# Four stacked image layers: selective scans, spectral polynomial layer, line scans

A Trainium2 kernel in Tile, and a series of changes to it. Each change is traced through the code, then its result is given.

The kernel runs `ss2d`, `spectral`, `lines` and `ss2d` in turn over a batch of images, passing whole images between layers through DRAM tiles. In the scan layers, `scans` walks blocks of up to 480 positions. ScalarE makes decay factors in PSUM, VectorE runs `tensor_tensor_scan`, GpSimd forms products, TensorE sums states with `wc["red"]`, and planned steps and generators slip the work of later blocks and of neighbouring images in between. `spectral` pipelines 11 bands per image through `widen`, `hidden`, `narrow` and `slim`, and steps `lower`, `heighten` and `norm` for the neighbouring images beside them. The code is traced under `tc.manual_schedule()`; Tile supplies the semaphores, and each tag's `bufs` decides how many of its tiles can live at once.

## The inputs

The reference program's inputs, by name, type and shape:

~~~text
x: float32 [8, 48, 48, 96]
L0_conv_in_proj_w: float32 [384, 96]
L0_conv_conv_w: float32 [192, 1, 3, 3]
L0_conv_conv_b: float32 [192]
L0_conv_x_proj_weight: float32 [4, 38, 192]
L0_conv_dt_projs_weight: float32 [4, 192, 6]
L0_conv_dt_projs_bias: float32 [4, 192]
L0_conv_A_logs: float32 [768, 16]
L0_conv_Ds: float32 [768]
L0_conv_out_norm_w: float32 [192]
L0_conv_out_norm_b: float32 [192]
L0_conv_out_proj_w: float32 [96, 192]
L1_conv_W1: float32 [384, 96]
L1_conv_b1: float32 [384]
L1_conv_W2: float32 [96, 384]
L1_conv_b2: float32 [96]
L1_conv_coef: float32 [384, 3]
L2_conv_in_w: float32 [4, 96, 384]
L2_conv_conv_w: float32 [4, 192, 4]
L2_conv_conv_b: float32 [4, 192]
L2_conv_xproj_w: float32 [4, 192, 38]
L2_conv_dt_w: float32 [4, 6, 192]
L2_conv_dt_b: float32 [4, 192]
L2_conv_A_log: float32 [4, 192, 16]
L2_conv_Dp: float32 [4, 192]
L2_conv_outp_w: float32 [4, 192, 96]
L2_conv_out_w: float32 [384, 96]
L2_conv_out_b: float32 [96]
L3_conv_in_proj_w: float32 [384, 96]
L3_conv_conv_w: float32 [192, 1, 3, 3]
L3_conv_conv_b: float32 [192]
L3_conv_x_proj_w: float32 [4, 38, 192]
L3_conv_dt_projs_w: float32 [4, 192, 6]
L3_conv_dt_projs_b: float32 [4, 192]
L3_conv_A_logs: float32 [768, 16]
L3_conv_Ds: float32 [768]
L3_conv_ln_g: float32 [192]
L3_conv_ln_b: float32 [192]
L3_conv_out_proj_w: float32 [96, 192]
~~~

## The kernel

This version passes the check below.

~~~python
from contextlib import ExitStack
import numpy as np
import concourse.bass as bass
import concourse.tile as tile
from concourse import mybir
from concourse._compat import with_exitstack
F32 = mybir.dt.float32
AF = mybir.ActivationFunctionType
ALU = mybir.AluOpType
PSUM = bass.MemoryType.PSUM
DRAM = bass.MemoryType.DRAM
H, W, C = 48, 48, 96
L = H * W
DH = 96
NS = 16
NK = 4
R = 6
NBC = 2 * NS + R
P = 128
SEG = 48
BLKS = [(0, 10), (10, 10), (20, 10), (30, 10), (40, 8)]
BMAX = 480
WMAX = BMAX + 1
NG = 8
ORDER = [(0, sg) for sg in range(4)] + [(1, sg) for sg in range(3, -1, -1)]
LOAD_BC = (2, 3, 6, 7)
LOAD_DD = (3, 4)
NBUF = 6
UP = 96
UG = 73
UR = 7
UCUT = (slice(0, 64), slice(64, UG))
NM = 3
FAR = 1e30
CH = 96
ON_POOL = {1: 1, 3: 2, 5: 1, 7: 2}
DIRS_SS = [(False, False), (True, False), (False, True), (True, True)]
DIRS_L2 = [(False, False), (False, True), (True, False), (True, True)]
def seq(t, col):
    if len(t.shape) == 2:
        return t.rearrange("p (h w) -> p w h" if col else "p (h w) -> p h w", w=W)
    return t.rearrange("p a (h w) -> p a w h" if col else "p a (h w) -> p a h w", w=W)
def rows(t, n):
    return t[:, :n].rearrange("p (r s) -> p r s", s=SEG)
class Block:
    def __init__(self, job, k, blk, first, last, rev):
        self.job, self.k, self.blk, self.first, self.last, self.rev = job, k, blk, first, last, rev
        self.r0, self.nr = BLKS[blk]
        self.n = self.nr * SEG
    def columns(self, restart):
        self.m = self.n + (0 if restart else 1)
        self.col = None if restart else self.n if self.rev else 0
        at = 0 if restart or self.rev else 1
        self.at = slice(at, at + self.n)
@with_exitstack
def vss_stack_kernel(ctx: ExitStack, tc: tile.TileContext, i: dict, out: bass.AP):
    nc = tc.nc
    nb = i["x"].shape[0]
    ctx.enter_context(tc.manual_schedule())
    const = ctx.enter_context(tc.tile_pool(name="const", bufs=1))
    dram = ctx.enter_context(tc.tile_pool(name="dram", bufs=1, space=DRAM))
    small = ctx.enter_context(tc.tile_pool(name="small", bufs=1))
    def images(name):
        return [dram.tile([C, L], F32, tag=f"{name}{b}", name=f"{name}{b}") for b in range(nb)]
    x1, x2, x3 = images("x1"), images("x2"), images("x3")
    def weights(pool, names):
        w = {}
        for name in names:
            shape = list(i[name].shape)
            w[name] = pool.tile(shape, F32, tag=f"w_{name}", name=f"w_{name}")
            nc.sync.dma_start(w[name], i[name])
        return w
    wc = weights(const, ("gmat", "ident", "red"))
    eps5 = const.tile([P, 1], F32, tag="eps5", name="eps5")
    nc.gpsimd.memset(eps5, 1e-5)
    ones = const.tile([DH, 1], F32, tag="ones", name="ones")
    nc.gpsimd.memset(ones, 1.0 / (2 * DH))
    mean = const.tile([DH, DH], F32, tag="mean", name="mean")
    nc.gpsimd.memset(mean, 1.0 / (2 * DH))
    def negexp(a):
        nc.scalar.activation(a, a, AF.Exp)
        nc.scalar.mul(a, a, -1.0)
    def broadcast(pool, name):
        n = i[name].shape[1]
        t = pool.tile([DH, n], F32, tag=f"w_{name}", name=f"w_{name}")
        nc.sync.dma_start(t, i[name].to_broadcast([DH, n]))
        return t
    def group_norm(x, into, psum, behind=lambda step: step()):
        got = {}
        yield from norm_scale(x, got, psum, behind)
        for r0, nr in BLKS:
            nc.scalar.activation(into(r0, nr), x[:, r0:r0 + nr, :], AF.Identity, bias=got["shift"], scale=got["rs"])
            yield
    def norm_scale(x, got, psum, behind=lambda step: step()):
        def mean_of(v):
            def run():
                got["p"] = psum()
                nc.tensor.matmul(got["p"][:C, :1], lhsT=wc["gmat"], rhs=v, start=True, stop=True)
            behind(run)
        st = small.tile([C, 6, nc.vector.BN_STATS_DIM], F32, tag="st", name="st")
        for n in range(6):
            nc.vector.bn_stats(st[:, n, :], x[:, 8 * n:8 * n + 8, :])
            if n % 2:
                yield
        mv = small.tile([C, 2], F32, tag="mv", name="mv")
        nc.vector.bn_aggr(mv, st)
        yield
        mean_of(mv[:, 0:1])
        yield
        gm = small.tile([C, 1], F32, tag="gm", name="gm")
        nc.vector.tensor_copy(gm, got["p"][:C, :1])
        dev = small.tile([C, 1], F32, tag="dev", name="dev")
        nc.vector.tensor_sub(dev, mv[:, 0:1], gm)
        nc.vector.tensor_mul(dev, dev, dev)
        nc.vector.tensor_add(dev, dev, mv[:, 1:2])
        for _ in range(7):
            yield
        mean_of(dev)
        yield
        rs = small.tile([C, 1], F32, tag="rs", name="rs", bufs=2)
        nc.scalar.activation(rs, got["p"][:C, :1], AF.Sqrt, bias=eps5[:C])
        yield
        nc.vector.reciprocal(rs, rs)
        shift = small.tile([C, 1], F32, tag="shift", name="shift", bufs=2)
        nc.vector.scalar_tensor_tensor(shift, gm, -1.0, rs, ALU.mult, ALU.mult)
        got["rs"], got["shift"] = rs, shift
        yield
    def scans(dirs, restart, a, pools, ps, stage1, opening, done, side, tail):
        blocks = [Block(job, k, blk, n == 0, n == len(BLKS) - 1, dirs[k][1])
                  for job in range(nb) for k in range(NK)
                  for n, blk in enumerate(range(len(BLKS))[::-1 if dirs[k][1] else 1])]
        for b in blocks:
            b.columns(restart)
        turns = [(b, q) for b in blocks for q in range(NG // 2)]
        nt = len(turns)
        carry = pools["carry"].tile([P, 24], F32, tag="carry", name="carry")
        zero = pools["carry"].tile([P, 6], F32, tag="zero", name="zero")
        nc.gpsimd.memset(zero, 0.0)
        dbus, das, bps, bcs, ys = {}, {}, {}, {}, {}
        later, ends = {}, []
        free = {n: 0 for n in range(NBUF)}
        def load_dd(b, half):
            t = pools["dd"].tile([P, 3 * 2 * WMAX], F32, tag="dd", name="dd")
            nc.sync.dma_start(t[:, :6 * b.m], b.dd[half].unsqueeze(1).to_broadcast([32, 4, 6 * b.m]))
            b.got[half] = t[:, :6 * b.m].rearrange("p (g t m) -> p g t m", g=3, t=2)
        def load_bc(t):
            b, slot = blocks[t // NG], t % NG
            sg = ORDER[slot][1]
            other = t - slot + NG - 1 - slot
            n = min(free, key=lambda n: free[n])
            free[n] = other
            r = pools["bc"].tile([P, 2 * BMAX], F32, tag=f"bc{n}", name=f"bc{n}")
            rows4 = b.bcd[8 * sg:8 * sg + 8, :].rearrange("(s w) n -> s (w n)", w=2)
            nc.sync.dma_start(r[:, :2 * b.n], rows4.unsqueeze(0).to_broadcast([32, 4, 2 * b.n]))
            bcs[t] = bcs[other] = r[:, :2 * b.n].rearrange("p (w n) -> p w n", w=2)
        def copy_b(t):
            if t >= NG * len(blocks):
                return
            b, slot = blocks[t // NG], t % NG
            if slot == NG // 2:
                bps[t] = bps[t - 1]
                return
            bps[t] = ps("b", 1)
            nc.scalar.copy(bps[t][:, :b.n], bcs[t][:, 0, :b.n])
        def units(tile, b, lo, hi):
            return tile[:, lo * b.m:hi * b.m].rearrange("p (u m) -> p u m", m=b.m)
        def make_dbu(t, engine):
            if t >= NG * len(blocks):
                return
            b, slot = blocks[t // NG], t % NG
            if t // 2 not in dbus:
                dbus[t // 2] = pools["dbu"].tile([P, 6 * WMAX], F32, tag="dbu", name="dbu")
            cut = 3 - ON_POOL.get(slot, 0)
            lo, hi = (0, cut) if engine is nc.vector else (cut, 3)
            if lo == hi:
                return
            o = units(dbus[t // 2], b, 3 * (slot % 2) + lo, 3 * (slot % 2) + hi)[:, :, b.at]
            du = b.got[ORDER[slot][0]][:, lo:hi, 1, b.at]
            by = bps[t][:, :b.n] if engine is nc.vector else bcs[t][:, 0, :b.n]
            engine.tensor_mul(o, du, by.unsqueeze(1).to_broadcast([P, hi - lo, b.n]))
        def bring(t):
            if t >= nt or restart:
                return
            b, q = turns[t]
            o = units(dbus[t], b, 0, 6)[:, :, b.col]
            nc.scalar.copy(o, zero if b.first else carry[:, 6 * q:6 * q + 6])
        def make_da(t, pair):
            if t >= nt:
                return
            b, q = turns[t]
            da = ps("da", 2, 1024)
            das[t, pair] = da
            for u in (2 * pair, 2 * pair + 1):
                half, sg = ORDER[2 * q + u // 3]
                ci = half * 12 + sg * 3 + u % 3
                at = (u - 2 * pair) * b.m
                nc.scalar.activation(da[:, at:at + b.m], b.got[half][:, u % 3, 0, :], AF.Exp, scale=a[:, b.k, ci:ci + 1])
        def scan(t, pair):
            b, q = turns[t]
            da = das.pop((t, pair))[:, :2 * b.m]
            db = dbus[t][:, 2 * pair * b.m:(2 * pair + 2) * b.m]
            if b.rev:
                da, db = da[:, ::-1], db[:, ::-1]
            nc.vector.tensor_tensor_scan(db, da, db, 0.0, ALU.mult, ALU.add)
        def keep(t, sub):
            b, q = turns[t]
            if b.last or restart:
                return
            last = b.at.start if b.rev else b.at.stop - 1
            nc.scalar.copy(carry[:, 6 * q + 3 * sub:6 * q + 3 * sub + 3], units(dbus[t], b, 3 * sub, 3 * sub + 3)[:, :, last])
        def make_hc(t, sub):
            b, q = turns[t]
            n = b.n
            h = units(dbus[t], b, 3 * sub, 3 * sub + 3)[:, :, b.at]
            nc.gpsimd.tensor_mul(h, h, bcs.pop(2 * t + sub)[:, 1, :n].unsqueeze(1).to_broadcast([P, 3, n]))
        def finish(at):
            while ends:
                b, half = ends.pop()
                for n, step in done(b, half, ys.pop((b, half))):
                    later.setdefault(at + n, []).append(step)
        def reduce(t, sub):
            b, q = turns[t]
            n = b.n
            half, slot = q // 2, 2 * (q % 2) + sub
            if slot == 0:
                ys[b, half] = ps("y", 1)
                lhsT, rhs = opening(b, half)
                nc.tensor.matmul(ys[b, half][:DH, :n], lhsT=lhsT, rhs=rhs, start=True, stop=False)
            y = ys[b, half]
            hc = units(dbus[t], b, 3 * sub, 3 * sub + 3)
            for g in range(3):
                nc.tensor.matmul(y[32 * g:32 * g + 32, :n], lhsT=wc["red"], rhs=hc[:, g, b.at], start=False, stop=(slot == 3))
            if slot == 3:
                ends.append((b, half))
            if sub == 1:
                dbus.pop(t)
        steps = {}
        def plan(b, at):
            b.got = {}
            sources(b, pools)
            for n, step in stage1(b).items():
                steps.setdefault(at + n, []).append(step)
        def run(t):
            for step in steps.pop(t, []):
                step()
        for n, b in enumerate(blocks[:2]):
            plan(b, NG * (n - 2))
        for t in range(-2 * NG, 0):
            run(t)
        for half in range(2):
            load_dd(blocks[0], half)
        for t in range(4):
            load_bc(t)
        for n in range(2):
            copy_b(n)
            make_dbu(n, nc.vector)
            make_dbu(n, nc.gpsimd)
        copy_b(2)
        bring(0)
        make_da(0, 0)
        beside = None
        def aside(at):
            for step in later.pop(at, []):
                step()
            nblk, slot = at // NG + 1, at % NG
            if nblk < len(blocks):
                if slot in LOAD_BC:
                    load_bc(NG * nblk + LOAD_BC.index(slot))
                if slot in LOAD_DD:
                    load_dd(blocks[nblk], LOAD_DD.index(slot))
            next(beside, None)
            run(at)
            while tail:
                tail.pop(0)()
        for t, (b, q) in enumerate(turns):
            at, nblk = 2 * t, t // (NG // 2)
            if q == 0:
                if nblk + 2 < len(blocks):
                    plan(blocks[nblk + 2], at)
                if b.k == 0 and b.first:
                    beside = side(b.job)
            scan(t, 0)
            if t > 0:
                keep(t - 1, 1)
                make_hc(t - 1, 1)
            make_dbu(at + 2, nc.vector)
            make_da(t, 1)
            make_dbu(at + 3, nc.gpsimd)
            if t > 0:
                reduce(t - 1, 0)
            scan(t, 1)
            make_da(t, 2)
            copy_b(at + 3)
            make_dbu(at + 3, nc.vector)
            aside(at)
            keep(t, 0)
            make_hc(t, 0)
            make_da(t + 1, 0)
            if t > 0:
                reduce(t - 1, 1)
            scan(t, 2)
            copy_b(at + 4)
            bring(t + 1)
            finish(at + 1)
            aside(at + 1)
            if q == NG // 2 - 1 and b.k == NK - 1 and b.last:
                for _ in beside:
                    while tail:
                        tail.pop(0)()
        keep(nt - 1, 1)
        make_hc(nt - 1, 1)
        for sub in range(2):
            reduce(nt - 1, sub)
        finish(2 * nt)
        while later:
            for step in later.pop(min(later)):
                step()
    def scan_pools(stack):
        def pool(name, bufs, **kw):
            return stack.enter_context(tc.tile_pool(name=name, bufs=bufs, **kw))
        ps = pool("ps", 1, space=PSUM)
        def psum(tag, bufs, n=512):
            return ps.tile([P, n], F32, tag=tag, name=f"ps_{tag}", bufs=bufs)
        pools = {"dd": pool("dd", 3), "bc": pool("bc", 1), "dbu": pool("dbu", 4),
                 "carry": pool("carry", 1), "dds": pool("dds", 1), "bcl": pool("bcl", 1),
                 "dr": pool("dr", 4, space=DRAM)}
        return pools, psum
    def sources(b, pools):
        b.dd = [pools["dr"].tile([32, 6 * b.m], F32, tag=f"dd{half}_{b.n}", name=f"dd{half}") for half in range(2)]
        b.bcd = pools["dr"].tile([2 * NS, b.n], F32, tag=f"bcd_{b.n}", name="bcd")
    def store_dd(b, half):
        nc.sync.dma_start(b.dd[half].rearrange("j (g m) -> g j m", g=3), b.dds[:, half, :2 * b.m])
    def sizes(b, half):
        t = b.dds[:, half]
        return [t[:, n * b.m:(n + 1) * b.m][:, b.at] for n in range(2)]
    def make_du(b, half, u):
        n = b.n
        dt, du = sizes(b, half)
        nc.gpsimd.tensor_mul(rows(du, n), rows(dt, n), u)
        if b.col is None:
            at = SEG - 1 if b.rev else 0
            nc.gpsimd.memset(rows(dt, n)[:, :, at:at + 1], FAR)
        else:
            nc.gpsimd.memset(b.dds[:, half, :2 * b.m].rearrange("p (t m) -> p t m", t=2)[:, :, b.col:b.col + 1], FAR)
    def ss2d(l, xin, xout, b0=0):
        stack = ExitStack()
        pools, ps = scan_pools(stack)
        def pool(name, bufs, **kw):
            return stack.enter_context(tc.tile_pool(name=name, bufs=bufs, **kw))
        wt, big, zp, lnp, xio = pool("wt", 1), pool("big", 3), pool("z", 1), pool("ln", 2), pool("xio", 2)
        zdr = pool("zdr", 3, space=DRAM)
        w = weights(wt, [f"{l}_{n}" for n in ("in", "cb", "xp", "dtb", "a", "d", "nw", "nb", "out")])
        dtw = wt.tile([NBC, NK, 2, DH], F32, tag="dtw", name="dtw")
        nc.sync.dma_start(dtw[2 * NS:], i[f"{l}_dtw"])
        a = w[f"{l}_a"]
        negexp(a)
        dsum = wt.tile([DH, 2], F32, tag="dsum", name="dsum")
        nc.vector.tensor_reduce(dsum, w[f"{l}_d"], mybir.AxisListType.X, ALU.add)
        dskip = wt.tile([DH, 2, DH], F32, tag="dskip", name="dskip")
        for half in range(2):
            nc.scalar.activation(dskip[:, half, :], wc["ident"], AF.Identity, scale=dsum[:, half:half + 1])
        taps = broadcast(wt, f"{l}_cw").rearrange("p (t e) -> p t e", t=9)
        nc.vector.tensor_mul(taps, taps, w[f"{l}_in"][:, :2 * DH].unsqueeze(1).to_broadcast([DH, 9, 2 * DH]))
        wnb = wt.tile([DH, 2, C], F32, tag="wnb", name="wnb")
        for half in range(2):
            nc.scalar.activation(wnb[:, half, :], w[f"{l}_out"][:, half, :], AF.Identity, scale=w[f"{l}_nb"][:, half:half + 1])
        xpad = wt.tile([C, H + 2, W + 2], F32, tag="xpad", name="xpad")
        nc.gpsimd.memset(xpad, 0.0)
        us, yss, zs = {}, {}, {}
        def side_psum():
            return ps("side", 1)
        def front(b):
            x = xpad[:, 1:1 + H, 1:1 + W]
            yield from group_norm(x, lambda r0, nr: xpad[:, 1 + r0:1 + r0 + nr, 1:1 + W], side_psum)
        def load_x(b):
            nc.sync.dma_start(xpad[:, 1:1 + H, 1:1 + W], seq(xin[b], False))
        def conv(b):
            us[b] = big.tile([DH, 2, L], F32, tag="big", name="u")
            zs[b] = zdr.tile([DH, 2, L], F32, tag="z", name="zd")
            for r0, nr in BLKS:
                n = nr * SEG
                for half in range(2):
                    pu = side_psum()
                    for slot in range(7):
                        for tap in ((0,), (1, 2), (3,), (4, 5), (6,), (7, 8), ())[slot]:
                            dy, dx = tap // 3, tap % 3
                            nc.tensor.matmul(pu[:DH, :n], lhsT=taps[:, tap, half * DH:(half + 1) * DH],
                                             rhs=xpad[:, r0 + dy:r0 + dy + nr, dx:dx + W],
                                             start=(tap == 0), stop=(tap == 8))
                        if slot == 6:
                            pz = ps("s1", 1)
                            nc.tensor.matmul(pz[:DH, :n], lhsT=w[f"{l}_in"][:, (2 + half) * DH:(3 + half) * DH],
                                             rhs=xpad[:, 1 + r0:1 + r0 + nr, 1:1 + W], start=True, stop=True)
                        yield
                    s = slice(r0 * W, r0 * W + n)
                    nc.scalar.activation(us[b][:, half, s], pu[:DH, :n], AF.Silu, bias=w[f"{l}_cb"][:, half:half + 1])
                    z = zp.tile([DH, BMAX], F32, tag="z", name="z")
                    nc.scalar.activation(z[:, :n], pz[:DH, :n], AF.Silu)
                    yield
                    nc.sync.dma_start(zs[b][:, half, s], z[:, :n])
        def post(b):
            y = yss[b]
            var = small.tile([CH, L // CH], F32, tag="var", name="var")
            for r0, nr in BLKS:
                n = nr * SEG
                s = slice(r0 * W, r0 * W + n)
                pm = side_psum()
                for half in range(2):
                    nc.tensor.matmul(pm[:DH, :n], lhsT=mean, rhs=y[:, half, s], start=(half == 0), stop=(half == 1))
                yield
                yc = y[:, :, s]
                nc.vector.tensor_sub(yc, yc, pm[:DH, :n].unsqueeze(1).to_broadcast([DH, 2, n]))
                yield
                sq = lnp.tile([DH, 2, BMAX], F32, tag="sq", name="sq", bufs=1)
                nc.scalar.activation(sq[:, :, :n], yc, AF.Square)
                yield
                pv = side_psum()
                for c in range(n // CH):
                    for half in range(2):
                        nc.tensor.matmul(pv[:CH, c:c + 1], lhsT=sq[:, half, c * CH:(c + 1) * CH], rhs=ones,
                                         start=(half == 0), stop=(half == 1))
                yield
                nc.vector.tensor_copy(var[:, r0 * W // CH:(r0 * W + n) // CH], pv[:CH, :n // CH])
                yield
            nc.scalar.activation(var, var, AF.Sqrt, bias=eps5[:CH])
            yield
            nc.vector.reciprocal(var, var)
            yield
            for r0, nr in BLKS:
                n = nr * SEG
                s = slice(r0 * W, r0 * W + n)
                z = lnp.tile([DH, 2, BMAX], F32, tag="zin", name="zin", bufs=1)
                nc.sync.dma_start(z[:, :, :n], zs[b][:, :, s])
                xi = xio.tile([C, BMAX], F32, tag="xi", name="xi")
                nc.sync.dma_start(xi[:, :n], xin[b][:, s])
                pr = side_psum()
                for c in range(n // CH):
                    at = r0 * W // CH + c
                    nc.tensor.matmul(pr[:DH, c * CH:(c + 1) * CH], lhsT=var[:, at:at + 1].to_broadcast([CH, DH]),
                                     rhs=wc["ident"], start=True, stop=True)
                yield
                for half in range(2):
                    nc.vector.scalar_tensor_tensor(y[:, half, s], y[:, half, s], w[f"{l}_nw"][:, half:half + 1], pr[:DH, :n],
                                                   ALU.mult, ALU.mult)
                yield
                nc.gpsimd.tensor_mul(y[:, :, s], y[:, :, s], z[:, :, :n])
                po = side_psum()
                for half in range(2):
                    nc.tensor.matmul(po[:C, :n], lhsT=wnb[:, half, :], rhs=z[:, half, :n], start=(half == 0), stop=False)
                yield
                for half in range(2):
                    nc.tensor.matmul(po[:C, :n], lhsT=w[f"{l}_out"][:, half, :], rhs=y[:, half, s],
                                     start=False, stop=(half == 1))
                yield
                nc.vector.tensor_add(xi[:, :n], xi[:, :n], po[:C, :n])
                yield
                nc.sync.dma_start(xout[b][:, s], xi[:, :n])
        def side(job):
            used = 0
            more = job + 1 < nb
            if more:
                load_x(job + 1)
            if job > 0:
                for _ in range(3):
                    used += 1
                    yield
                for _ in post(job - 1):
                    used += 1
                    yield
            if more:
                for _ in front(job + 1):
                    used += 1
                    yield
                while used < 10 * NG:
                    used += 1
                    yield
                yield from conv(job + 1)
        def stage1(b):
            n = b.n
            u = seq(us[b.job], dirs[b.k][0])[:, :, b.r0:b.r0 + b.nr, :]
            got = {}
            def raw(half):
                got["p"] = ps("s1", 1)
                nc.tensor.matmul(got["p"][:DH, :n], lhsT=dtw[2 * NS:, b.k, half, :], rhs=b.bcl[2 * NS:, :n],
                                 start=True, stop=True)
            def biased(half):
                nc.scalar.activation(sizes(b, half)[0], got["p"][:DH, :n], AF.Identity,
                                     bias=w[f"{l}_dtb"][:, b.k, half:half + 1])
            def s0():
                got["p"] = ps("s1", 1)
                for half in range(2):
                    nc.tensor.matmul(got["p"][:NBC, :n], lhsT=w[f"{l}_xp"][:, b.k, half, :], rhs=u[:, half],
                                     start=(half == 0), stop=(half == 1))
            def s1():
                b.bcl = pools["bcl"].tile([NBC, BMAX], F32, tag="bcl", name="bcl")
                nc.scalar.copy(b.bcl[:, :n], got["p"][:NBC, :n])
            def s3():
                nc.sync.dma_start(b.bcd, b.bcl[:2 * NS, :n])
                b.dds = pools["dds"].tile([DH, 2, 2 * WMAX], F32, tag="dds", name="dds")
                biased(0)
            def s5():
                biased(1)
                both = b.dds[:, :, b.at]
                nc.scalar.activation(both, both, AF.Softplus)
            def du(half):
                return lambda: make_du(b, half, u[:, half])
            def store(half):
                return lambda: store_dd(b, half)
            return {0: s0, 1: s1, 2: lambda: raw(0), 3: s3, 4: lambda: raw(1), 5: s5, 6: du(0), 7: du(1),
                    NG + 1: store(0), NG + 2: store(1)}
        def so_far(b, half):
            if b.job not in yss:
                yss[b.job] = big.tile([DH, 2, L], F32, tag="big", name="ysum")
            return seq(yss[b.job][:, half], dirs[b.k][0])[:, b.r0:b.r0 + b.nr, :]
        def opening(b, half):
            if b.k == 0:
                return dskip[:, half, :], us[b.job][:, half, b.r0 * W:b.r0 * W + b.n]
            return wc["ident"], so_far(b, half)
        def done(b, half, y):
            nc.scalar.copy(so_far(b, half), rows(y[:DH], b.n))
            return []
        dirs = DIRS_SS
        load_x(0)
        for _ in front(0):
            pass
        for _ in conv(0):
            pass
        scans(dirs, False, a, pools, ps, stage1, opening, done, side, [])
        for _ in post(nb - 1):
            pass
        stack.close()
    def lines(xin, xout):
        stack = ExitStack()
        pools, ps = scan_pools(stack)
        def pool(name, bufs, **kw):
            return stack.enter_context(tc.tile_pool(name=name, bufs=bufs, **kw))
        wt, xpool, up, gp = pool("wt", 1), pool("x", 2), pool("u", 3), pool("gated", 1)
        w = weights(wt, [f"l2_{n}" for n in ("inz", "cb", "xp", "dtb", "a", "d", "outb")])
        dtw = wt.tile([NBC, NK, 2, DH], F32, tag="dtw", name="dtw")
        nc.sync.dma_start(dtw[2 * NS:], i["l2_dtw"])
        a = w["l2_a"]
        negexp(a)
        taps = broadcast(wt, "l2_cw").rearrange("p (k t e) -> p k t e", k=NK, t=4)
        diag = wt.tile([DH, NK, 2, DH], F32, tag="diag", name="diag")
        wo = wt.tile([DH, NK, 2, C], F32, tag="wo", name="wo")
        wl = {}
        for name in ("l2_outpt", "l2_out", "l2_inu"):
            shape = i[name].shape
            t = pools["dbu"].tile([P, 6 * WMAX], F32, tag="dbu", name="dbu")
            t = t[:shape[0], :int(np.prod(shape[1:]))]
            nc.sync.dma_start(t, i[name].rearrange("p k h c -> p (k h c)" if len(shape) == 4 else "p k c -> p (k c)"))
            wl[name] = t.rearrange("p (k h c) -> p k h c" if len(shape) == 4 else "p (k c) -> p k c",
                                   **dict(zip("kh", shape[1:-1])))
        for k in range(NK):
            nc.vector.tensor_mul(taps[:, k], taps[:, k], wl["l2_inu"][:, k].unsqueeze(1).to_broadcast([DH, 4, 2 * DH]))
            for half in range(2):
                nc.scalar.activation(diag[:, k, half, :], wc["ident"], AF.Identity, scale=w["l2_d"][:, k, half:half + 1])
                p = ps("s1", 2)
                nc.tensor.matmul(p[:DH, :C], lhsT=wl["l2_outpt"][:, k, half, :], rhs=wl["l2_out"][:, k, :],
                                 start=True, stop=True)
                nc.scalar.copy(wo[:, k, half, :], p[:DH, :C])
        pad, step = 3, W + 3
        xpads = []
        for n in range(2):
            t = wt.tile([C, (H + 2 * pad) * step + 2 * pad], F32, tag=f"xpad{n}", name=f"xpad{n}")
            nc.gpsimd.memset(t, 0.0)
            xpads.append(t)
        xs = {}
        def shift(t, dy, dx):
            at = (pad + dy) * step + pad + dx
            return t[:, at:at + H * step].rearrange("p (h w) -> p h w", w=step)[:, :, :W]
        def load_x(b):
            xs[b] = xpool.tile([C, L], F32, tag="x", name="x")
            nc.sync.dma_start(xs[b], xin[b])
        def front(b, behind=lambda step: step()):
            xp = xpads[b % 2]
            yield from group_norm(seq(xs[b], False), lambda r0, nr: shift(xp, 0, 0)[:, r0:r0 + nr, :], lambda: ps("s1", 2),
                                  behind)
        def stage1(b):
            n = b.n
            col, rev = dirs[b.k]
            xp = xpads[b.job % 2]
            got = {}
            def shifted(off):
                v = shift(xp, off, 0).rearrange("p h w -> p w h") if col else shift(xp, 0, off)
                return v[:, b.r0:b.r0 + b.nr, :]
            def conv(half):
                def run():
                    got["u", half] = ps("s1", 2)
                    for tap in range(4):
                        off = tap - 3 if not rev else 3 - tap
                        nc.tensor.matmul(got["u", half][:DH, :n], lhsT=taps[:, b.k, tap, half * DH:(half + 1) * DH],
                                         rhs=shifted(off), start=(tap == 0), stop=(tap == 3))
                return run
            def s2():
                b.ub = up.tile([DH, 2, BMAX], F32, tag="ub", name="ub")
                for half in range(2):
                    nc.scalar.activation(b.ub[:, half, :n], got["u", half][:DH, :n], AF.Silu,
                                         bias=w["l2_cb"][:, b.k, half:half + 1])
            def s3():
                got["p"] = ps("s1", 2)
                for half in range(2):
                    nc.tensor.matmul(got["p"][:NBC, :n], lhsT=w["l2_xp"][:, b.k, half, :], rhs=b.ub[:, half, :n],
                                     start=(half == 0), stop=(half == 1))
            def s4():
                b.bcl = pools["bcl"].tile([NBC, BMAX], F32, tag="bcl", name="bcl")
                nc.scalar.copy(b.bcl[:, :n], got["p"][:NBC, :n])
            def s5():
                s4()
                for half in range(2):
                    got[half] = ps("s1", 2)
                    nc.tensor.matmul(got[half][:DH, :n], lhsT=dtw[2 * NS:, b.k, half, :], rhs=b.bcl[2 * NS:, :n],
                                     start=True, stop=True)
            def s6():
                nc.sync.dma_start(b.bcd, b.bcl[:2 * NS, :n])
                b.dds = pools["dds"].tile([DH, 2, 2 * WMAX], F32, tag="dds", name="dds")
                for half in range(2):
                    nc.scalar.activation(sizes(b, half)[0], got[half][:DH, :n], AF.Softplus,
                                         bias=w["l2_dtb"][:, b.k, half:half + 1])
            def s7():
                for half in range(2):
                    got["z", half] = ps("s1", 2)
                    nc.tensor.matmul(got["z", half][:DH, :n], lhsT=w["l2_inz"][:, b.k, half * DH:(half + 1) * DH],
                                     rhs=shifted(0), start=True, stop=True)
                make_du(b, 0, rows(b.ub[:, 0], n))
            def s8():
                b.zb = up.tile([DH, 2, BMAX], F32, tag="zb", name="zb")
                for half in range(2):
                    nc.scalar.activation(b.zb[:, half, :n], got["z", half][:DH, :n], AF.Silu)
                make_du(b, 1, rows(b.ub[:, 1], n))
            def store(half):
                return lambda: store_dd(b, half)
            return {1: conv(0), 2: conv(1), 3: s2, 4: s3, 5: s5, 6: s6, 7: s7, 8: s8,
                    NG + 1: store(0), NG + 2: store(1)}
        def opening(b, half):
            return diag[:, b.k, half, :], b.ub[:, half, :b.n]
        gated, tail = {}, []
        def done(b, half, y):
            n = b.n
            if half == 0:
                gated[b] = gp.tile([DH, 2, BMAX], F32, tag="gated", name="gated")
            nc.vector.tensor_mul(gated[b][:, half, :n], b.zb[:, half, :n], y[:DH, :n])
            if half == 0:
                return []
            got = {}
            def project():
                got["o"] = ps("s1", 2)
                t = gated.pop(b)
                for h in range(2):
                    nc.tensor.matmul(got["o"][:C, :n], lhsT=wo[:, b.k, h, :], rhs=t[:, h, :n], start=(h == 0), stop=(h == 1))
            def add():
                xv = seq(xs[b.job], dirs[b.k][0])[:, b.r0:b.r0 + b.nr, :]
                v = rows(got["o"][:C], n)
                if b.k == 0:
                    nc.vector.scalar_tensor_tensor(xv, v, w["l2_outb"], xv, ALU.add, ALU.add)
                else:
                    nc.vector.tensor_add(xv, xv, v)
                if b.k == NK - 1 and b.last:
                    nc.sync.dma_start(xout[b.job], xs[b.job])
            return [(2, project), (3, add)]
        def side(job):
            if job + 1 < nb:
                for _ in range(NG):
                    yield
                load_x(job + 1)
                for _ in range(3 * NG + 2):
                    yield
                yield from front(job + 1, tail.append)
        dirs = DIRS_L2
        load_x(0)
        for _ in front(0):
            pass
        scans(dirs, True, a, pools, ps, stage1, opening, done, side, tail)
        stack.close()
    def spectral(xin, xout):
        stack = ExitStack()
        def pool(name, bufs, **kw):
            return stack.enter_context(tc.tile_pool(name=name, bufs=bufs, **kw))
        wt, xpool, xtp, xhp, upp, zp, row, pp, dr = (
            pool("wt", 1), pool("x", 4), pool("xt", 1), pool("xh", 1), pool("up", 2), pool("z", 1), pool("row", 2),
            pool("ps", 1, space=PSUM), pool("dr", 2, space=DRAM))
        def ps(tag, bufs):
            return pp.tile([P, 512], F32, tag=tag, name=f"ps_{tag}", bufs=bufs)
        w = weights(wt, ("l1_w1", "l1_w1h", "l1_b1", "l1_w2", "l1_b2", "l1_coef", "upt", "downt"))
        coef, w2 = w["l1_coef"], w["l1_w2"]
        w2q = wt.tile([P, NM, C], F32, tag="w2q", name="w2q")
        w2l = wt.tile([P, NM, C], F32, tag="w2l", name="w2l")
        c01 = wt.tile([P, NM], F32, tag="c01", name="c01")
        nc.vector.tensor_mul(c01, coef[:, :, 1], w["l1_b1"])
        nc.vector.tensor_add(c01, c01, coef[:, :, 0])
        for m in range(NM):
            nc.vector.tensor_scalar(w2q[:, m, :], w2[:, m, :], coef[:, m, 2:3], None, ALU.mult)
            nc.vector.tensor_scalar(w2l[:, m, :], w2[:, m, :], coef[:, m, 1:2], None, ALU.mult)
        wlin = wt.tile([C, C], F32, tag="wlin", name="wlin")
        p = ps("a", 2)
        for m in range(NM):
            nc.tensor.matmul(p[:C, :C], lhsT=w["l1_w1h"][:, m, :], rhs=w2l[:, m, :], start=(m == 0), stop=(m == NM - 1))
        nc.scalar.copy(wlin, p[:C, :C])
        p = ps("a", 2)
        for m in range(NM):
            nc.tensor.matmul(p[:C, :1], lhsT=w2[:, m, :], rhs=c01[:, m:m + 1], start=(m == 0), stop=(m == NM - 1))
        bias = wt.tile([C, 1], F32, tag="bias", name="bias")
        nc.vector.tensor_add(bias, p[:C, :1], w["l1_b2"])
        bands = [(h0, min(UR, UG - h0)) for h0 in range(0, UG, UR)]
        xs, xts, norms, ups, ydd, wls = {}, {}, {}, {}, {}, {}
        def load(b):
            if b >= nb:
                return
            xs[b] = xpool.tile([C, L], F32, tag="x", name="x")
            nc.sync.dma_start(xs[b], xin[b])
            xts[b] = xtp.tile([H, C, W], F32, tag="xt", name="xt")
            nc.sync.dma_start(xts[b], xin[b].rearrange("c (h w) -> h c w", w=W))
        def heighten(b):
            if b >= nb:
                return
            xh = xhp.tile([UG, W, C], F32, tag="xh", name="xh")
            xt = xts.pop(b)
            for n, c0 in enumerate(range(0, C, 10)):
                ncs = min(10, C - c0)
                pu = ps("a", 2)
                nc.tensor.matmul(pu[:UG, :ncs * W], lhsT=w["upt"], rhs=xt[:, c0:c0 + ncs, :], start=True, stop=True)
                o = xh[:, :, c0:c0 + ncs].rearrange("p w c -> p c w")
                v = rows(pu[:UG], ncs * W)
                if n % 2:
                    nc.scalar.copy(o, v)
                else:
                    nc.vector.tensor_copy(o, v)
                yield
            d = dr.tile([UG, W, C], F32, tag="upd", name="upd")
            for s in UCUT:
                nc.sync.dma_start(d[s], xh[s])
            ups[b] = upp.tile([W, UG, C], F32, tag="up", name="up")
            nc.sync.dma_start(ups[b], d.rearrange("h w c -> w h c"))
        def norm(b):
            if b >= nb:
                return
            norms[b] = {}
            yield from norm_scale(seq(xs[b], False), norms[b], lambda: ps("a", 2))
            wl = row.tile([C, C], F32, tag="wl", name="wl", bufs=3)
            nc.scalar.activation(wl, wlin, AF.Identity, scale=norms[b]["rs"])
            p = ps("a", 2)
            nc.tensor.matmul(p[:C, :1], lhsT=wlin, rhs=norms[b]["shift"], start=True, stop=True)
            bl = row.tile([C, 1], F32, tag="bl", name="bl", bufs=3)
            nc.vector.tensor_add(bl, bias, p[:C, :1])
            wls[b] = wl, bl
            yield
        def lower(b):
            if b < 0:
                return
            z = zp.tile([UG, W, C], F32, tag="z", name="z")
            d = ydd.pop(b).rearrange("w h c -> h w c")
            for s in UCUT:
                nc.sync.dma_start(z[s], d[s])
            for _ in range(12):
                yield
            x, (wl, bl) = xs.pop(b), wls.pop(b)
            for w0 in range(0, W, 10):
                nw = min(10, W - w0)
                xv = seq(x, True)[:, w0:w0 + nw, :]
                po = ps("a", 2)
                nc.tensor.matmul(po[:C, :nw * H], lhsT=wl, rhs=xv, start=True, stop=False)
                for j in range(nw):
                    nc.tensor.matmul(po[:C, j * H:(j + 1) * H], lhsT=z[:, w0 + j, :], rhs=w["downt"],
                                     start=False, stop=(j == nw - 1))
                nc.vector.scalar_tensor_tensor(xv, rows(po[:C], nw * H), bl, xv, ALU.add, ALU.add)
                yield
            nc.sync.dma_start(xout[b], x)
        xus, hqs, yms = {}, {}, {}
        def widen(b, n):
            h0, nh = bands[n]
            px = ps("a", 2)
            for j in range(nh):
                nc.tensor.matmul(px[:C, j * UG:(j + 1) * UG], lhsT=ups[b][:, h0 + j, :], rhs=w["upt"], start=True, stop=True)
            xus[n] = row.tile([C, UR * UG], F32, tag="xu", name="xu")
            nc.vector.tensor_scalar(xus[n][:, :nh * UG], px[:C, :nh * UG], norms[b]["rs"], norms[b]["shift"], ALU.mult, ALU.add)
        def hidden(n):
            m7 = bands[n][1] * UG
            hqs[n] = row.tile([P, NM, UR * UG], F32, tag="hq", name="hq")
            xu = xus.pop(n)
            for m in range(NM):
                ph = ps("h", 3)
                nc.tensor.matmul(ph[:, :m7], lhsT=w["l1_w1"][:, m * P:(m + 1) * P], rhs=xu[:, :m7], start=True, stop=True)
                nc.scalar.activation(hqs[n][:, m, :m7], ph[:, :m7], AF.Square, bias=w["l1_b1"][:, m:m + 1])
        def narrow(n):
            nh = bands[n][1]
            hq = hqs.pop(n)
            yms[n] = row.tile([UG, UR * C], F32, tag="ym", name="ym")
            for part, j0 in enumerate(range(0, nh, 4)):
                j1 = min(nh, j0 + 4)
                py = ps("y", 3)
                for j in range(j0, j1):
                    for m in range(NM):
                        nc.tensor.matmul(py[:UG, (j - j0) * C:(j - j0 + 1) * C], lhsT=hq[:, m, j * UG:(j + 1) * UG],
                                         rhs=w2q[:, m, :], start=(m == 0), stop=(m == NM - 1))
                if part:
                    nc.scalar.copy(yms[n][:, j0 * C:j1 * C], py[:UG, :(j1 - j0) * C])
                else:
                    nc.vector.tensor_copy(yms[n][:, j0 * C:j1 * C], py[:UG, :(j1 - j0) * C])
        def slim(b, n):
            h0, nh = bands[n]
            ym = yms.pop(n)
            yd = row.tile([W, UR * C], F32, tag="yd", name="yd")
            for part, j0 in enumerate(range(0, nh, 4)):
                j1 = min(nh, j0 + 4)
                pd = ps("y", 3)
                nc.tensor.matmul(pd[:W, :(j1 - j0) * C], lhsT=w["downt"], rhs=ym[:, j0 * C:j1 * C], start=True, stop=True)
                if part:
                    nc.scalar.copy(yd[:, j0 * C:j1 * C], pd[:W, :(j1 - j0) * C])
                else:
                    nc.vector.tensor_copy(yd[:, j0 * C:j1 * C], pd[:W, :(j1 - j0) * C])
            nc.sync.dma_start(ydd[b][:, h0:h0 + nh, :], yd[:, :nh * C].rearrange("p (h c) -> p h c", c=C))
        load(0)
        for g in (heighten(0), norm(0)):
            for _ in g:
                pass
        load(1)
        last = len(bands) - 1
        for b in range(nb):
            ydd[b] = dr.tile([W, UG, C], F32, tag="ydd", name="ydd")
            beside = [lower(b - 1), heighten(b + 1), norm(b + 1)]
            for n in range(-1, last + 3):
                if n + 1 <= last:
                    widen(b, n + 1)
                if 0 <= n <= last:
                    hidden(n)
                if 1 <= n <= last + 1:
                    narrow(n - 1)
                if n >= 2:
                    slim(b, n - 2)
                for g in beside + beside:
                    next(g, None)
            for g in beside:
                for _ in g:
                    pass
            load(b + 2)
        for _ in lower(nb - 1):
            pass
        stack.close()
    ss2d("l0", i["x"], x1)
    spectral(x1, x2)
    lines(x2, x3)
    ss2d("l3", x3, out)
def _halves(a):
    a = a.reshape(*a.shape[:-1], 2, DH)
    return np.moveaxis(a, -1, 0)
def _per_chunk(a):
    a = a.reshape(NK, 2, 3, 32, 4, 4)
    return a.transpose(3, 5, 0, 1, 4, 2).reshape(P, NK, 24)
def _bc_first(a):
    bc = a[..., R:].reshape(*a.shape[:-1], 2, NS)
    return np.concatenate([np.moveaxis(bc, -2, -1).reshape(*a.shape[:-1], 2 * NS), a[..., :R]], axis=-1)
def _filters():
    n, m = np.arange(UG, dtype=np.float64), np.arange(H, dtype=np.float64)
    lo = UP // 4
    f = np.arange(-lo, lo + 1)
    wave = np.cos(2 * np.pi * (n[:, None] / UG - 2 * m[None, :] / UP)[..., None] * f)
    up = 2.0 / UP * wave.sum(-1)
    edge = np.where(np.abs(f) == lo, 0.5, 1.0)
    down = 1.0 / UG * (wave * edge).sum(-1)
    return np.float32(up.T), np.float32(down)
def _layouts(v):
    x = v["x"]
    d = {"x": x.transpose(0, 3, 1, 2).reshape(x.shape[0], C, L)}
    for l, p, names in (
        ("l0", "L0_conv_", ("x_proj_weight", "dt_projs_weight", "dt_projs_bias", "out_norm_w", "out_norm_b")),
        ("l3", "L3_conv_", ("x_proj_w", "dt_projs_w", "dt_projs_b", "ln_g", "ln_b")),
    ):
        xp, dtw, dtb, nw, nb = (v[p + n] for n in names)
        d[f"{l}_in"] = v[p + "in_proj_w"].T
        d[f"{l}_cw"] = v[p + "conv_w"].reshape(2 * DH, 9).T.reshape(1, -1)
        d[f"{l}_cb"] = _halves(v[p + "conv_b"])
        d[f"{l}_xp"] = _bc_first(xp.reshape(NK, NBC, 2, DH).transpose(3, 0, 2, 1))
        d[f"{l}_dtw"] = dtw.reshape(NK, 2, DH, R).transpose(3, 0, 1, 2)
        d[f"{l}_dtb"] = _halves(dtb)
        d[f"{l}_a"] = _per_chunk(v[p + "A_logs"])
        d[f"{l}_d"] = _halves(v[p + "Ds"].reshape(NK, 2 * DH)).transpose(0, 2, 1)
        d[f"{l}_nw"] = _halves(nw)
        d[f"{l}_nb"] = _halves(nb)
        d[f"{l}_out"] = v[p + "out_proj_w"].reshape(C, 2, DH).transpose(2, 1, 0)
    p = "L2_conv_"
    d["l2_inu"], d["l2_inz"] = np.split(v[p + "in_w"].transpose(1, 0, 2), 2, axis=-1)
    d["l2_cw"] = v[p + "conv_w"].transpose(0, 2, 1).reshape(1, -1)
    d["l2_cb"] = _halves(v[p + "conv_b"])
    d["l2_xp"] = _bc_first(v[p + "xproj_w"].reshape(NK, 2, DH, NBC).transpose(2, 0, 1, 3))
    d["l2_dtw"] = v[p + "dt_w"].reshape(NK, R, 2, DH).transpose(1, 0, 2, 3)
    d["l2_dtb"] = _halves(v[p + "dt_b"])
    d["l2_a"] = _per_chunk(v[p + "A_log"])
    d["l2_d"] = _halves(v[p + "Dp"])
    d["l2_outpt"] = v[p + "outp_w"].reshape(NK, 2, DH, C).transpose(3, 0, 1, 2)
    d["l2_out"] = v[p + "out_w"].reshape(NK, C, C).transpose(1, 0, 2)
    d["l2_outb"] = v[p + "out_b"].reshape(C, 1)
    p = "L1_conv_"
    d["l1_w1"] = v[p + "W1"].T
    d["l1_w1h"] = v[p + "W1"].reshape(NM, P, C).transpose(1, 0, 2)
    d["l1_b1"] = v[p + "b1"].reshape(NM, P).T
    d["l1_w2"] = v[p + "W2"].T.reshape(NM, P, C).transpose(1, 0, 2)
    d["l1_b2"] = v[p + "b2"].reshape(C, 1)
    d["l1_coef"] = v[p + "coef"].reshape(NM, P, 3).transpose(1, 0, 2)
    d["upt"], d["downt"] = _filters()
    d["ident"] = np.eye(C, dtype=np.float32)
    d["gmat"] = np.kron(np.eye(32), np.full((3, 3), 1 / 3)).astype(np.float32)
    d["red"] = np.repeat(np.eye(32, dtype=np.float32), 4, axis=0)
    return {k: np.ascontiguousarray(a) for k, a in d.items()}
def kernel(**inputs):
    import concourse.bacc as bacc
    from concourse.bass_utils import run_bass_kernel_spmd
    arrays = {f"in_{k}_dram": a for k, a in _layouts({k: np.asarray(a) for k, a in inputs.items()}).items()}
    nc = bacc.Bacc("TRN2", target_bir_lowering=False, num_devices=1)
    ins = {k[3:-5]: nc.dram_tensor(k, a.shape, mybir.dt.from_np(a.dtype), kind="ExternalInput").ap()
           for k, a in arrays.items()}
    nb = arrays["in_x_dram"].shape[0]
    out = nc.dram_tensor("out_0_dram", (nb, C, L), F32, kind="ExternalOutput").ap()
    with tile.TileContext(nc) as tc:
        vss_stack_kernel(tc, ins, out)
    r = run_bass_kernel_spmd(nc, [arrays], core_ids=[0])
    y = r.results[0]["out_0_dram"]
    return np.ascontiguousarray(y.reshape(nb, C, H, W).transpose(0, 2, 3, 1))
~~~

## The check

Each version is built for the chip and then run in the instruction-level simulator with its race detector on. The run must end, and the outputs must be finite and agree with the reference within bounds. A version can fail by a data race (a PSUM bank conflict among them), a semaphore race, a deadlock, NaN or inf, wrong values, a read of memory that it has not written, or a refusal by the build. The simulator fills memory that was never written with NaN and refuses most reads of bytes that still belong to an earlier tile. Tile gives a tile its slot at its first write; tiles of one tag take their slots in the order in which the code first writes them, while other ready work may be reordered; a deadlock over slots is found when the kernel is built.

## Change 1, to the kernel above

~~~diff
--- before.py
+++ after.py
@@ -736,11 +736,11 @@
                 return
             norms[b] = {}
             yield from norm_scale(seq(xs[b], False), norms[b], lambda: ps("a", 2))
-            wl = row.tile([C, C], F32, tag="wl", name="wl", bufs=3)
+            wl = row.tile([C, C], F32, tag="wl", name="wl")
             nc.scalar.activation(wl, wlin, AF.Identity, scale=norms[b]["rs"])
             p = ps("a", 2)
             nc.tensor.matmul(p[:C, :1], lhsT=wlin, rhs=norms[b]["shift"], start=True, stop=True)
-            bl = row.tile([C, 1], F32, tag="bl", name="bl", bufs=3)
+            bl = row.tile([C, 1], F32, tag="bl", name="bl")
             nc.vector.tensor_add(bl, bias, p[:C, :1])
             wls[b] = wl, bl
             yield
~~~

The change drops `bufs=3` from the `wl` and `bl` tiles in `norm`, so both tags take the two slots that `row` gives by default. Two things are to be checked: whether `norm(b + 1)` can first write `wl` without waiting on work that itself waits behind that write, and whether the same holds for `bl` against the last read by `lower(b - 1)` on the vector engine.

`lower` yields 12 times and then once per group, so its groups `w0` = 0 to 40 are steps 13 to 17. `norm` passes 15 yields in `norm_scale` and writes `wl` and `bl` on step 16. `beside + beside` gives two rounds per `n`, so at b = 1 step 16 falls in n = 6 and group 40 in n = 7. In a batch of three or more, images 0 and 1 then hold both slots of each tag while image 2's pair is to be written, and group 40 is the last reader of image 0's pair.

The `wl` activation therefore stops ScalarE. The `bl` `tensor_add` stops VectorE, because the `scalar_tensor_tensor` that frees the slot stands behind it, and that queue is strict FIFO (the Trainium skill, "PSUM — Partial Sum Buffer").

TensorE goes on into n = 7: `widen` takes an `a` slot, `hidden(7)` three `h` slots, `narrow(6)` two `y` slots, and `slim(5)` the third. The second `pd` of `slim(5)` is a fourth `y` tile against 3 slots, each unread by the stopped engines. TensorE halts ahead of group 40, so neither old tile is ever released.

Verdict: it deadlocks.

Result: the version deadlocked.

~~~text
DeadlockException: Deadlock detected!
Tile wl_30326 (needed by I-30327, InstActivation from kernel.py::740) is waiting for a slot of tag 'wl' (without tag= or offset=, a tile's tag is its name) of pool 'row' (bufs=2); all of that tag's slots are held by wl_29210, wl_29627.
Tile bl_30330 (needed by I-30331, InstTensorTensor from kernel.py::744) is waiting for a slot of tag 'bl' (without tag= or offset=, a tile's tag is its name) of pool 'row' (bufs=2); all of that tag's slots are held by bl_29214, bl_29631.
Tile ps_y_30382 (needed by I-30383, InstMatmult from kernel.py::806) is waiting for a slot of tag 'y' of pool 'ps' (bufs=3); all of that tag's slots are held by ps_y_30353, ps_y_30367, ps_y_30379.
If the tiles on a line above must be live at the same time, raise bufs= for their tag or give some of them another tag.
[cut]
~~~

## Change 2, to the kernel above

~~~diff
--- before.py
+++ after.py
@@ -29,7 +29,6 @@
 UP = 96
 UG = 73
 UR = 7
-UCUT = (slice(0, 64), slice(64, UG))
 NM = 3
 FAR = 1e30
 CH = 96
@@ -727,8 +726,7 @@
                     nc.vector.tensor_copy(o, v)
                 yield
             d = dr.tile([UG, W, C], F32, tag="upd", name="upd")
-            for s in UCUT:
-                nc.sync.dma_start(d[s], xh[s])
+            nc.sync.dma_start(d, xh)
             ups[b] = upp.tile([W, UG, C], F32, tag="up", name="up")
             nc.sync.dma_start(ups[b], d.rearrange("h w c -> w h c"))
         def norm(b):
@@ -736,11 +734,11 @@
                 return
             norms[b] = {}
             yield from norm_scale(seq(xs[b], False), norms[b], lambda: ps("a", 2))
-            wl = row.tile([C, C], F32, tag="wl", name="wl", bufs=3)
+            wl = row.tile([C, C], F32, tag="wl", name="wl")
             nc.scalar.activation(wl, wlin, AF.Identity, scale=norms[b]["rs"])
             p = ps("a", 2)
             nc.tensor.matmul(p[:C, :1], lhsT=wlin, rhs=norms[b]["shift"], start=True, stop=True)
-            bl = row.tile([C, 1], F32, tag="bl", name="bl", bufs=3)
+            bl = row.tile([C, 1], F32, tag="bl", name="bl")
             nc.vector.tensor_add(bl, bias, p[:C, :1])
             wls[b] = wl, bl
             yield
@@ -748,11 +746,8 @@
             if b < 0:
                 return
             z = zp.tile([UG, W, C], F32, tag="z", name="z")
-            d = ydd.pop(b).rearrange("w h c -> h w c")
-            for s in UCUT:
-                nc.sync.dma_start(z[s], d[s])
-            for _ in range(12):
-                yield
+            nc.sync.dma_start(z, ydd.pop(b).rearrange("w h c -> h w c"))
+            yield
             x, (wl, bl) = xs.pop(b), wls.pop(b)
             for w0 in range(0, W, 10):
                 nw = min(10, W - w0)
@@ -817,7 +812,8 @@
         last = len(bands) - 1
         for b in range(nb):
             ydd[b] = dr.tile([W, UG, C], F32, tag="ydd", name="ydd")
-            beside = [lower(b - 1), heighten(b + 1), norm(b + 1)]
+            beside = [lower(b - 1), heighten(b + 1)]
+            norming = norm(b + 1)
             for n in range(-1, last + 3):
                 if n + 1 <= last:
                     widen(b, n + 1)
@@ -827,9 +823,12 @@
                     narrow(n - 1)
                 if n >= 2:
                     slim(b, n - 2)
-                for g in beside + beside:
-                    next(g, None)
-            for g in beside:
+                if n >= 0:
+                    g = beside[n >= 6]
+                    for _ in range(2):
+                        next(g, None)
+                        next(norming, None)
+            for g in (*beside, norming):
                 for _ in g:
                     pass
             load(b + 2)
~~~

The change removes `UCUT`, gives `wl` and `bl` two slots, and steps `lower`, then `heighten`, with `norm` alongside as `norming`. Two things are to be checked: whether `lower(b - 1)` issues its last reads of `wl` and `bl` before `norm(b + 1)` writes them, and whether `got["p"]` in `norm_scale` is read before the two slots of PSUM tag `a` come round again.

`lower` now yields once before its first group, so groups `w0` = 0 to 40 are steps 2 to 6. `beside[n >= 6]` picks `lower` for n = 0 to 5, two steps each, which puts group 40 at n = 2. `norming` also takes two steps per `n` from n = 0, and `norm` writes `wl` and `bl` on step 16, at n = 7. The last reads of image b − 1 are queued five bands ahead of those writes, so each write waits only on earlier work, and two slots carry images b and b + 1.

In `norm_scale` the first `mean_of` is step 5 and the `gm` copy step 6, both at n = 2; between them only `lower`'s sixth step takes an `a` tile. The second is step 13 and the `Sqrt` step 14, both at n = 6, with one `heighten` tile between. Two slots hold each pair, and the following `px` waits on a reader already issued.

Both loops over `UCUT` became one transfer of all 73 rows. `heighten` needs 11 steps and n = 6 to 12 offers 14.

Verdict: it passes the check.

Result: the version passed the check.

## Change 3, on top of change 2

~~~diff
--- before.py
+++ after.py
@@ -495,17 +495,19 @@
                 nc.scalar.copy(b.bcl[:, :n], got["p"][:NBC, :n])
             def s3():
                 nc.sync.dma_start(b.bcd, b.bcl[:2 * NS, :n])
+                raw(0)
+            def s4():
                 b.dds = pools["dds"].tile([DH, 2, 2 * WMAX], F32, tag="dds", name="dds")
                 biased(0)
-            def s5():
-                biased(1)
+                raw(1)
+            def s6():
                 both = b.dds[:, :, b.at]
                 nc.scalar.activation(both, both, AF.Softplus)
             def du(half):
                 return lambda: make_du(b, half, u[:, half])
             def store(half):
                 return lambda: store_dd(b, half)
-            return {0: s0, 1: s1, 2: lambda: raw(0), 3: s3, 4: lambda: raw(1), 5: s5, 6: du(0), 7: du(1),
+            return {0: s0, 1: s1, 3: s3, 4: s4, 5: lambda: biased(1), 6: s6, 7: du(0), 8: du(1),
                     NG + 1: store(0), NG + 2: store(1)}
         def so_far(b, half):
             if b.job not in yss:
@@ -539,7 +541,8 @@
         nc.sync.dma_start(dtw[2 * NS:], i["l2_dtw"])
         a = w["l2_a"]
         negexp(a)
-        taps = broadcast(wt, "l2_cw").rearrange("p (k t e) -> p k t e", k=NK, t=4)
+        flat = broadcast(wt, "l2_cw")
+        taps = flat[:DH, :NK * 4 * 2 * DH].rearrange("p (k t e) -> p k t e", k=NK, t=4)
         diag = wt.tile([DH, NK, 2, DH], F32, tag="diag", name="diag")
         wo = wt.tile([DH, NK, 2, C], F32, tag="wo", name="wo")
         wl = {}
~~~

The change moves the `raw(0)`, `biased(0)`, Softplus and `make_du` steps of `stage1` in `ss2d` to later slots, and takes `taps` from a slice of `flat`. Two things are to be checked: whether each `got["p"]` is read before the single `s1` slot passes to the next `raw` or to `pz`, and whether `b.dds` is complete before `store_dd` reads it.

Tag `s1` has one slot in `ss2d`. `s0` fills it at step 0 and the copy in `s1` reads it at step 1. `raw(0)` fills it at step 3; in `s4`, `biased(0)` reads it before `raw(1)` refills it, and `biased(1)` reads that at step 5. `conv` takes 8 yields per half and starts after 80 counted yields (3 + 52 in `post` + 20 in `front` is only 75, padded to 80), so its `pz` is written at slot 6 of a block and read at slot 7. In `aside`, `next(beside, None)` precedes `run(at)`. Step 6 is only Softplus, and the next `s0` comes at slot 0. The slot is read before each handover.

`biased(0)` and `biased(1)` fill the dt columns `b.at` at steps 4 and 5, and Softplus covers both halves at step 6. `make_du` runs at steps 7 and 8; it writes the du columns and sets `b.col` of dt and du to `FAR`. All 2m columns exist before `store_dd` at steps 9 and 10.

The slice of `flat` is 4 · 4 · 192 = 3072 wide, the full row that `taps` needs.

Verdict: it passes the check.

Result: the version passed the check.

## Change 4, to the kernel above

~~~diff
--- before.py
+++ after.py
@@ -740,7 +740,7 @@
             nc.scalar.activation(wl, wlin, AF.Identity, scale=norms[b]["rs"])
             p = ps("a", 2)
             nc.tensor.matmul(p[:C, :1], lhsT=wlin, rhs=norms[b]["shift"], start=True, stop=True)
-            bl = row.tile([C, 1], F32, tag="bl", name="bl", bufs=3)
+            bl = row.tile([C, 1], F32, tag="bl", name="bl")
             nc.vector.tensor_add(bl, bias, p[:C, :1])
             wls[b] = wl, bl
             yield
~~~

The change drops `bufs=3` from the `bl` tile in `norm`, leaving it the two slots of `row`, while `wl` keeps three. Two things are to be checked: whether the `tensor_add` that first writes `bl` for `b + 1` can be issued without waiting on a later vector instruction of `lower(b - 1)`, and whether PSUM `p`, read by that `tensor_add`, is released before tag `a` needs its slot.

`norm` writes `bl` on its step 16, the second round of n = 6. `lower` yields 12 times first, so its groups are steps 13 to 17, and group `w0` = 40 comes in the first round of n = 7. At b = 1, in a batch of three or more, the two `bl` slots belong to images 0 and 1, and image 0's is last read by `nc.vector.scalar_tensor_tensor(xv, rows(po[:C], nw * H), bl, xv, ALU.add, ALU.add)` of group 40. That instruction follows the `tensor_add` on VectorE, whose queue is strict FIFO (the Trainium skill, "PSUM — Partial Sum Buffer"). The write waits on a reader queued behind it.

Tag `a` has 2 slots. One holds `p`, whose reader is the stopped `tensor_add`. `widen(b, 8)` opens n = 7 and fills the other with `px`, whose reader `nc.vector.tensor_scalar` stands behind the same `tensor_add`.

ScalarE gets its third `wl` slot and keeps running. It empties part 1 of `narrow(6)`, which gives the fourth `y` tile of n = 7 its slot, so TensorE reaches group 40. There `po` is a third `a` tile with both slots unread. Without `po` the `scalar_tensor_tensor` has no input, image 0's `bl` stays held, and the `tensor_add` never starts.

Verdict: it deadlocks.

Result: the version deadlocked.

~~~text
DeadlockException: Deadlock detected!
Tile bl_30330 (needed by I-30331, InstTensorTensor from kernel.py::744) is waiting for a slot of tag 'bl' (without tag= or offset=, a tile's tag is its name) of pool 'row' (bufs=2); all of that tag's slots are held by bl_29214, bl_29631.
Tile ps_a_30386 (needed by I-30387, InstMatmult from kernel.py::761) is waiting for a slot of tag 'a' of pool 'ps' (bufs=2); all of that tag's slots are held by ps_a_30328, ps_a_30332.
If the tiles on a line above must be live at the same time, raise bufs= for their tag or give some of them another tag.
  line 913, in kernel: with tile.TileContext(nc) as tc:
~~~

## Change 5, to the kernel above

~~~diff
--- before.py
+++ after.py
@@ -496,17 +496,19 @@
                 nc.scalar.copy(b.bcl[:, :n], got["p"][:NBC, :n])
             def s3():
                 nc.sync.dma_start(b.bcd, b.bcl[:2 * NS, :n])
+                raw(0)
+            def s4():
                 b.dds = pools["dds"].tile([DH, 2, 2 * WMAX], F32, tag="dds", name="dds")
                 biased(0)
-            def s5():
-                biased(1)
+                raw(1)
+            def s6():
                 both = b.dds[:, :, b.at]
                 nc.scalar.activation(both, both, AF.Softplus)
             def du(half):
                 return lambda: make_du(b, half, u[:, half])
             def store(half):
                 return lambda: store_dd(b, half)
-            return {0: s0, 1: s1, 2: lambda: raw(0), 3: s3, 4: lambda: raw(1), 5: s5, 6: du(0), 7: du(1),
+            return {0: s0, 1: s1, 3: s3, 4: s4, 5: lambda: biased(1), 6: s6, 7: du(0), 8: du(1),
                     NG + 1: store(0), NG + 2: store(1)}
         def so_far(b, half):
             if b.job not in yss:
@@ -540,7 +542,8 @@
         nc.sync.dma_start(dtw[2 * NS:], i["l2_dtw"])
         a = w["l2_a"]
         negexp(a)
-        taps = broadcast(wt, "l2_cw").rearrange("p (k t e) -> p k t e", k=NK, t=4)
+        flat = broadcast(wt, "l2_cw")
+        taps = flat[:DH, :NK * 4 * 2 * DH].rearrange("p (k t e) -> p k t e", k=NK, t=4)
         diag = wt.tile([DH, NK, 2, DH], F32, tag="diag", name="diag")
         wo = wt.tile([DH, NK, 2, C], F32, tag="wo", name="wo")
         wl = {}
~~~

The change respaces the `stage1` steps of `ss2d`, placing `raw(0)` in `s3`, `biased(0)` and `raw(1)` in `s4`, and Softplus in `s6`, and slices `flat` for `taps`. Two things are to be checked: whether the one `dds` slot is stored by `store_dd` before the next block writes it, and whether the one `s1` slot is free at each `raw` and at `pz`.

Counting from a block's `plan`, `dds` is first written by `biased(0)` at step 4. `biased(1)` follows at 5, Softplus at 6, `make_du` at 7 and 8, and `store_dd` at `NG + 1` = 9 and `NG + 2` = 10. The next block is planned 8 steps later, so its first write to the single `dds` slot is at 12, after both stores in the trace. `load_dd` reads the DRAM copies at 11 and 12. The slot changes hands after its last reader was issued.

Tag `s1` has one slot. It is filled at step 0 and read at 1, filled by `raw(0)` at 3 and read by `biased(0)` at 4, then refilled by `raw(1)` in the same `s4` and read at 5. `side` pads to `10 * NG` yields and `conv` takes 8 per half, so `pz` is written at slot 6 and read at slot 7. Within `aside`, `next(beside, None)` runs before `run(at)`: the step beside the live `pz` is Softplus, which takes no `s1` tile.

`flat[:DH, :NK * 4 * 2 * DH]` spans 96 partitions and all 3072 columns, so `taps` has the same elements.

Verdict: it passes the check.

Result: the version passed the check.
